# A change to a kernel

A Trainium2 kernel in Tile for eight cores. Each change is traced through the code before it is run; then its result is given, and at the end why.

## The inputs

From the reference program:

~~~python
kernel_name = 'mk_xattn_ffn_d1_seqx_r4_9a0e3e'
~~~

The reference program's inputs, by name, type and shape, before any split over the cores:

~~~text
x: bfloat16 [1, 2048, 256]
ctx_512: bfloat16 [1, 1601, 128]
L0_xattn_Wq: bfloat16 [256, 256]
L0_xattn_Wkv: bfloat16 [512, 128]
L0_xattn_Wo: bfloat16 [256, 256]
L0_ffn_kernel_router_DE: bfloat16 [256, 8]
L0_ffn_kernel_gating_EDF: bfloat16 [8, 256, 512]
L0_ffn_kernel_up_EDF: bfloat16 [8, 256, 512]
L0_ffn_kernel_down_EFD: bfloat16 [8, 512, 256]
~~~

## The kernel

This version passes the check below.

~~~python
import contextlib
import numpy as np
import concourse.bass as bass
from concourse import mybir
from concourse.masks import make_identity
from concourse.kernels.custom_comms.mesh import tile_mesh_allgather_device
F32 = mybir.dt.float32
BF = mybir.dt.bfloat16
ACT = mybir.ActivationFunctionType
ALU = mybir.AluOpType
T = 256
QB = 64
NB = T // QB
S = 1601
NJ = 12
E = 8
FF = 512
def input_shard_spec():
    return {"x": (None, ("core_a", "core_b", "hbm"), None)}
def _consts():
    c = np.zeros((128, 436), np.float32)
    p = np.arange(128)
    c[:, 0] = (p // 16) % 2 == 0
    c[:, 1] = (p // 16) % 2 == 1
    for h in range(8):
        c[:, 2 + h] = p // 16 == h
        c[:, 18 + 8 + h] = p // 16 == h
    for h in range(16):
        c[h, 34 + h % 2] = 1.0
        a = 164 + (h // 2) * 34 + (h % 2) * 17
        c[h, a:a + 17] = 1.0
    c[:, 36:164] = np.eye(128)
    return c
class _Buf:
    def __init__(self, pool):
        self.pool, self.users, self.left, self.t = pool, [], 0, None
class _Op:
    def __init__(self, eng, dur, fn, deps, p, acq, use, t):
        self.eng, self.dur, self.fn, self.p, self.acq, self.use, self.t = eng, dur, fn, p, acq, use, t
        self.deps = [d for d in deps if d is not None]
        self.outs, self.n, self.ready, self.end = [], len(self.deps), t, None
class _Sched:
    LAT = {("PE", "PE"): 0, ("DVE", "DVE"): 127, ("ACT", "ACT"): 30}
    def __init__(self, caps):
        self.caps, self.ops = dict(caps), []
    def op(self, eng, dur, fn, *deps, p=0.0, acq=None, use=(), t=0):
        o = _Op(eng, dur, fn, deps, p, acq, list(use), t)
        for d in o.deps:
            d.outs.append(o)
        for bf in o.use + ([acq] if acq else []):
            bf.users.append(o)
            bf.left += 1
        self.ops.append(o)
        return o
    def run(self):
        free = dict.fromkeys(("PE", "ACT", "DVE", "POOL"), 0)
        wait = {e: [o for o in self.ops if o.eng == e and o.n == 0] for e in free}
        now, running, order, todo = 0, [], [], len(self.ops)
        while todo or running:
            for e in free:
                if free[e] > now:
                    continue
                best = None
                for o in wait[e]:
                    if o.ready <= now and (o.acq is None or self.caps[o.acq.pool] > 0):
                        if best is None or o.p < best.p:
                            best = o
                if best is None:
                    continue
                wait[e].remove(best)
                if best.acq is not None:
                    self.caps[best.acq.pool] -= 1
                d = best.dur * (1.6 if e == "PE" and now < 7000 else 1)
                best.end = free[e] = now + d
                running.append(best)
                order.append(best)
                todo -= 1
            nxt = [o.end for o in running] + [o.ready for e in free for o in wait[e] if o.ready > now]
            assert nxt, "no operation can start"
            now = min(nxt)
            for o in [o for o in running if o.end <= now]:
                running.remove(o)
                for bf in o.use + ([o.acq] if o.acq else []):
                    bf.left -= 1
                    if bf.left == 0:
                        self.caps[bf.pool] += 1
                for c in o.outs:
                    c.n -= 1
                    c.ready = max(c.ready, o.end + self.LAT.get((o.eng, c.eng), 100))
                    if c.n == 0:
                        wait[c.eng].append(c)
        return order
def kernel(tc, ins, outs):
    nc = tc.nc
    x_d = ins["x"][0]
    z_d = ins["ctx_512"][0]
    wq_d, wkv_d, wo_d = ins["L0_xattn_Wq"], ins["L0_xattn_Wkv"], ins["L0_xattn_Wo"]
    wr_d = ins["L0_ffn_kernel_router_DE"]
    wg_d, wu_d, wd_d = (ins["L0_ffn_kernel_gating_EDF"], ins["L0_ffn_kernel_up_EDF"],
                        ins["L0_ffn_kernel_down_EFD"])
    out_d = outs[0][0]
    const_d = nc.inline_tensor(_consts(), name="kconsts")
    with contextlib.ExitStack() as st:
        cp = st.enter_context(tc.sbuf_pool(name="cp", bufs=1))
        wk = st.enter_context(tc.sbuf_pool(name="wk", bufs=2))
        ptp = st.enter_context(tc.sbuf_pool(name="ptp", bufs=12))
        ps_s = st.enter_context(tc.psum_pool(name="ps_s", bufs=2))
        ps_o = st.enter_context(tc.psum_pool(name="ps_o", bufs=1))
        ps_g = st.enter_context(tc.psum_pool(name="ps_g", bufs=2))
        ps_d = st.enter_context(tc.psum_pool(name="ps_d", bufs=1))
        ET = mybir.EngineType
        ordered = st.enter_context(contextlib.ExitStack())
        ordered.enter_context(tc.manual_schedule(engines={ET.PE, ET.Activation, ET.DVE}))
        sch = _Sched({"s": 2, "g": 2, "o": 1, "d": 1, "pt": 11})
        cur = [sch]
        def op(*a, **k):
            return cur[0].op(*a, **k)
        cst = cp.tile([128, 436], F32, name="cst")
        x_sb = cp.tile([128, 2, 256], BF, name="x_sb")
        z_sb = cp.tile([128, 13, 128], BF, name="z_sb")
        z64 = cp.tile([128, 128], BF, name="z64")
        wkv_sb = cp.tile([128, 4, 128], BF, name="wkv_sb")
        wq_sb = cp.tile([128, 2, 256], BF, name="wq_sb")
        wo_sb = cp.tile([128, 2, 256], BF, name="wo_sb")
        xr = x_d.rearrange("(t p) d -> p t d", p=128)
        wkvr = wkv_d.rearrange("(o p) l -> p o l", p=128)
        nc.sync.dma_start(out=x_sb[:, 0], in_=xr[:, 0])
        nc.scalar.dma_start(out=wkv_sb[:, 0], in_=wkvr[:, 0])
        nc.sync.dma_start(out=z_sb[:, 0:4, :], in_=z_d[0:512, :].rearrange("(p j) l -> p j l", p=128))
        nc.scalar.dma_start(out=wq_sb[:], in_=wq_d.rearrange("(o p) i -> p o i", p=128))
        nc.sync.dma_start(out=cst[:, 0:36], in_=const_d[:, 0:36])
        nc.sync.dma_start(out=z_sb[:, 4:12, :], in_=z_d[512:1536, :].rearrange("(p j) l -> p j l", p=128))
        nc.sync.dma_start(out=wkv_sb[:, 1:4], in_=wkvr[:, 1:4])
        nc.sync.dma_start(out=x_sb[:, 1], in_=xr[:, 1])
        nc.sync.dma_start(out=z64[0:64, :], in_=z_d[1536:1600, :])
        nc.sync.dma_start(out=z64[64:128, :], in_=z_d[1536:1600, :])
        nc.sync.dma_start(out=z_sb[0:1, 12, :], in_=z_d[1600:1601, :])
        nc.sync.dma_start(out=cst[:, 36:436], in_=const_d[:, 36:436])
        nc.sync.dma_start(out=wo_sb[:], in_=wo_d.rearrange("(o p) i -> p o i", p=128))
        x_res = cp.tile([64, NB, 256], BF, name="x_res")
        nc.sync.dma_start(out=x_res[:], in_=x_d.rearrange("(b p) d -> p b d", p=64))
        wr_b = cp.tile([128, 2, 8], BF, name="wr_b")
        nc.sync.dma_start(out=wr_b[:], in_=wr_d.rearrange("(k p) e -> p k e", p=128))
        wg = cp.tile([128, E, 2, FF], BF, name="wg")
        wu = cp.tile([128, E, 2, FF], BF, name="wu")
        wd = cp.tile([128, E, 4, 256], BF, name="wd")
        for e in range(E):
            nc.sync.dma_start(out=wg[:, e], in_=wg_d[e].rearrange("(k p) f -> p k f", p=128))
            nc.sync.dma_start(out=wu[:, e], in_=wu_d[e].rearrange("(k p) f -> p k f", p=128))
            nc.sync.dma_start(out=wd[:, e], in_=wd_d[e].rearrange("(f p) d -> p f d", p=128))
        vcopy = nc.vector.tensor_copy
        acopy = nc.scalar.copy
        def gbuf(shape, dt, name):
            return ps_g.tile(shape, dt, name=name, tag="g")
        def pe_evac(name, shape, dt, mm, evs, *deps, dur, p, t=0, pool="g", pe_p=None):
            bf = _Buf(pool)
            def go():
                bf.t = gbuf(shape, dt, name)
                mm(bf.t)
            m = op("PE", dur, go, *deps, p=p if pe_p is None else pe_p, acq=bf, t=t)
            return [op(e, d, (lambda f=f: f(bf.t)), m, p=pp, use=[bf]) for e, d, f, pp in evs]
        zz = cp.tile([128, 512], BF, name="zz")
        identb = cp.tile([128, 128], BF, name="identb")
        ident = cst[:, 36:164]
        nhalf = cp.tile([128, 2], F32, name="nhalf")
        onesb = cp.tile([128, 128], BF, name="onesb")
        tb = cp.tile([1, 1], F32, name="tb")
        V = cp.tile([128, NJ, 16, 17], BF, name="V")
        VL = cp.tile([128, 4, 2, 34], BF, name="VL")
        v1r = cp.tile([1, 16, 17], BF, name="v1r")
        Qp = [cp.tile([128, 2, T], BF, name=f"Qp{u}") for u in range(2)]
        Qz = [cp.tile([128, 4, 2, T], BF, name=f"Qz{u}") for u in range(2)]
        wr = cp.tile([128, 2, 8], F32, name="wr")
        o_zz = op("DVE", 280, lambda: nc.vector.memset(zz[:], 0.0), p=-9)
        op("ACT", 1400, lambda: nc.scalar.activation(tb[:], zz[0:1, 0:1], ACT.Exp), o_zz, p=-9, t=1400)
        o_id = op("POOL", 1700, lambda: make_identity(nc, identb[:]), p=-9)
        o_c = op("POOL", 170, lambda: (nc.gpsimd.memset(nhalf[:], -0.5), nc.gpsimd.memset(onesb[:], 1.0)), p=-8)
        o_qz0 = op("DVE", 1080, lambda: nc.vector.memset(Qz[0][:], 0.0), p=-8)
        def warm(n):
            dum = ps_d.tile([128, 512], F32, name="dum", tag="d")
            for _ in range(n):
                nc.tensor.matmul(dum[:], zz[:, 0:128], zz[:])
        op("PE", 1320, lambda: warm(5), o_zz, p=-9)
        xn = cp.tile([128, 2, 256], BF, name="xn")
        def ln1(t, arr, p):
            st1 = cp.tile([128, 6], F32, name=f"st1{t}")
            mv1 = cp.tile([128, 2], F32, name=f"mv1{t}")
            ve1 = cp.tile([128, 1], F32, name=f"ve1{t}")
            rs1 = cp.tile([128, 1], F32, name=f"rs1{t}")
            def f():
                nc.vector.bn_stats(st1[:], x_sb[:, t, :])
                nc.vector.bn_aggr(mv1[:], st1[:])
                nc.vector.tensor_scalar(ve1[:], mv1[:, 1:2], 1e-5, None, ALU.add)
            a = op("DVE", 740, f, p=p, t=arr)
            b = op("POOL", 505, lambda: nc.gpsimd.tensor_tensor(rs1[:], ve1[:], nhalf[:, 0:1], ALU.pow), a, o_c, p=-5)
            return op("DVE", 256, lambda: nc.vector.tensor_scalar(
                xn[:, t, :], x_sb[:, t, :], mv1[:, 0:1], rs1[:], ALU.subtract, ALU.mult), b, p=p)
        wkvT = cp.tile([128, 512], BF, name="wkvT")
        wqT = cp.tile([128, 2, 256], BF, name="wqT")
        zT = cp.tile([128, 13 * 128], BF, name="zT")
        zT1 = cp.tile([128, 1], BF, name="zT1")
        KT = [cp.tile([128, 13 * 128], BF, name=f"KT{u}") for u in range(2)]
        K1 = [cp.tile([128, 1], F32, name=f"K1{u}") for u in range(2)]
        xnT = cp.tile([128, 2, 256], BF, name="xnT")
        def tr4(src, n):
            def mm(ps):
                for i in range(n):
                    nc.tensor.transpose(ps[:, i * 128:(i + 1) * 128], src(i), identb[:])
            return mm
        def ztrans(c, eng, p, t):
            cp_ = acopy if eng == "ACT" else vcopy
            return pe_evac("pz", [128, 512], BF, tr4(lambda i: z_sb[:, 4 * c + i, :], 4),
                           [(eng, 478 if eng == "ACT" else 331, lambda ps: cp_(zT[:, c * 512:(c + 1) * 512], ps[:]), p)],
                           o_id, dur=264, p=p, t=t)[0]
        def kproj(u, c, eng, p, *deps):
            cp_ = acopy if eng == "ACT" else vcopy
            def mm(ps):
                nc.tensor.matmul(ps[:], wkvT[:, u * 128:(u + 1) * 128], zT[:, c * 512:(c + 1) * 512])
            return pe_evac("pk", [128, 512], F32, mm,
                           [(eng, 478 if eng == "ACT" else 598, lambda ps: cp_(KT[u][:, c * 512:(c + 1) * 512], ps[:]), p)],
                           *deps, dur=263, p=p)[0]
        def vproj(j0, p, *deps):
            def mm(ps):
                for i in range(2):
                    nc.tensor.matmul(ps[:, i, :], zT[:, (j0 + i) * 128:(j0 + i + 1) * 128], wkvT[:, 256:512])
            return pe_evac("pv", [128, 2, 256], F32, mm,
                           [("DVE", 598, lambda ps: vcopy(V[:, j0:j0 + 2, :, 0:16],
                                                          ps[:].rearrange("p i (h d) -> p i h d", d=16)), p)],
                           *deps, dur=263, p=p)[0]
        def xtrans(t, p, *deps):
            def mm(ps):
                for k in range(2):
                    nc.tensor.transpose(ps[:, k, :], xn[:, t, k * 128:(k + 1) * 128], identb[:])
            return pe_evac("px", [128, 2, 128], BF, mm,
                           [("DVE", 198, lambda ps: vcopy(xnT[:, :, t * 128:(t + 1) * 128], ps[:]), p)],
                           *deps, dur=132, p=p)[0]
        o_qz1 = op("POOL", 1735, lambda: nc.gpsimd.memset(Qz[1][:], 0.0), p=3)
        def qproj(u, t, p, *deps):
            ts = slice(t * 128, (t + 1) * 128)
            def mm(ps):
                for k in range(2):
                    nc.tensor.matmul(ps[:], wqT[:, k, u * 128:(u + 1) * 128], xnT[:, k, ts],
                                     start=(k == 0), stop=(k == 1))
            def ev(ps):
                for par in range(2):
                    nc.vector.tensor_scalar(Qp[u][:, par, ts], ps[:], cst[:, par:par + 1], None, ALU.mult)
            q = pe_evac("pqq", [128, 128], F32, mm, [("DVE", 516, ev, p)], *deps, dur=132, p=p)[0]
            def z():
                for g in range(4):
                    rs = slice(32 * g, 32 * g + 32)
                    nc.gpsimd.tensor_copy(Qz[u][rs, g, :, ts], Qp[u][rs, :, ts])
            return q, op("POOL", 1344, z, q, o_qz1 if u else o_qz0, p=t)
        J = -7.0
        o_xn0 = ln1(0, 2200, J)
        o_wk0 = pe_evac("pw", [128, 128], BF, tr4(lambda i: wkv_sb[:, 0, :], 1),
                        [("ACT", 158, lambda ps: acopy(wkvT[:, 0:128], ps[:]), J)], o_id, dur=66, p=J, t=2720)[0]
        o_z = [ztrans(0, "ACT", J, 3200)]
        o_xt0 = xtrans(0, J, o_xn0)
        def wq_mm(ps):
            for k in range(2):
                for o in range(2):
                    nc.tensor.transpose(ps[:, k, o * 128:(o + 1) * 128], wq_sb[:, o, k * 128:(k + 1) * 128], identb[:])
        o_wq = pe_evac("pq", [128, 2, 256], BF, wq_mm, [("DVE", 331, lambda ps: vcopy(wqT[:], ps[:]), J)],
                       o_id, dur=264, p=J, t=3650)[0]
        o_k = {(0, 0): kproj(0, 0, "ACT", J, o_wk0, o_z[0])}
        o_q = {(0, 0): qproj(0, 0, J, o_wq, o_xt0)}
        o_z.append(ztrans(1, "ACT", J + 1, 4700))
        jp = iter(range(1, 100))
        def nj():
            return 1 + next(jp) * 0.01
        o_k[0, 1] = kproj(0, 1, "DVE", J + 1, o_wk0, o_z[1])
        o_wkr = pe_evac("pwr", [128, 384], BF, tr4(lambda i: wkv_sb[:, i + 1, :], 3),
                        [("DVE", 265, lambda ps: vcopy(wkvT[:, 128:512], ps[:]), nj())], o_id, dur=198, p=nj(), t=5150)[0]
        o_z.append(ztrans(2, "DVE", nj(), 4700))
        o_k[0, 2] = kproj(0, 2, "DVE", nj(), o_wk0, o_z[2])
        o_q[1, 0] = qproj(1, 0, nj(), o_wq, o_xt0)
        o_k[1, 0] = kproj(1, 0, "DVE", nj(), o_wkr, o_z[0])
        o_v = {}
        o_v[0] = vproj(0, nj(), o_wkr, o_z[0])
        o_v[2] = vproj(2, nj(), o_wkr, o_z[0])
        o_k[1, 1] = kproj(1, 1, "DVE", nj(), o_wkr, o_z[1])
        o_v[4] = vproj(4, nj(), o_wkr, o_z[1])
        o_v[6] = vproj(6, nj(), o_wkr, o_z[1])
        o_k[1, 2] = kproj(1, 2, "DVE", nj(), o_wkr, o_z[2])
        o_v[8] = vproj(8, nj(), o_wkr, o_z[2])
        o_v[10] = vproj(10, nj(), o_wkr, o_z[2])
        o_vm = op("POOL", 848, lambda: nc.gpsimd.memset(V[:, :, :, 16:17], 1.0), p=1)
        def vlm():
            nc.gpsimd.memset(VL[:], 0.0)
            nc.gpsimd.memset(VL[0:64, :, 0, :].rearrange("p g (a c) -> p g a c", a=2)[:, :, :, 16:17], 1.0)
            nc.gpsimd.memset(VL[64:128, :, 1, :].rearrange("p g (a c) -> p g a c", a=2)[:, :, :, 16:17], 1.0)
            nc.gpsimd.memset(v1r[:], 1.0)
        o_vl = op("POOL", 600, vlm, p=2)
        o_wr = op("POOL", 136, lambda: nc.gpsimd.tensor_copy(wr[:], wr_b[:]), p=4, t=8200)
        woT = cp.tile([128, 2, 256], BF, name="woT")
        o_wo = []
        for o in range(2):
            wops = [cp.tile([128, 8, 16], BF, name=f"wop{o}{par}") for par in range(2)]
            def wcp(o=o, wops=wops):
                for par in range(2):
                    nc.gpsimd.tensor_copy(
                        wops[par][:], wo_sb[:, o, :].rearrange("p (r a d) -> p r a d", a=2, d=16)[:, :, par, :])
            c = op("POOL", 460, wcp, p=5, t=7700)
            def womm(ps, wops=wops):
                for par in range(2):
                    nc.tensor.transpose(ps[:, par, :], wops[par][:].rearrange("p r d -> p (r d)"), identb[:])
            o_wo.append(pe_evac("pw2", [128, 2, 128], BF, womm,
                                [("DVE", 198, lambda ps, o=o: vcopy(woT[:, :, o * 128:(o + 1) * 128], ps[:]), 3)],
                                c, o_id, dur=132, p=3)[0])
        V1 = cp.tile([16, 272], BF, name="V1")
        P1 = cp.tile([16, NB, 2, QB], BF, name="P1")
        kbs = [cp.tile([128, 16], BF, name=f"kb{u}") for u in range(2)]
        def lt_mm(ps):
            nc.tensor.transpose(ps[:, 0:128], z64[:], identb[:])
            nc.tensor.transpose(ps[:, 128:129], z_sb[0:1, 12, :], identb[0:1, 0:1])
        def lt_ev(ps):
            vcopy(zT[:, 1536:1664], ps[:, 0:128])
            vcopy(zT1[:], ps[:, 128:129])
        o_lt = pe_evac("pz3", [128, 256], BF, lt_mm, [("DVE", 200, lt_ev, nj())], o_id, dur=176, p=nj(), t=6300)[0]
        o_lk = []
        for u in range(2):
            def lk_mm(ps, u=u):
                nc.tensor.matmul(ps[:, 0:64], wkvT[:, u * 128:(u + 1) * 128], zT[:, 1536:1600])
                nc.tensor.matmul(ps[:, 64:65], wkvT[:, u * 128:(u + 1) * 128], zT1[:])
            def lk_ev(ps, u=u):
                vcopy(KT[u][:, 1536:1600], ps[:, 0:64])
                vcopy(K1[u][:], ps[:, 64:65])
                nc.vector.tensor_scalar(kbs[u][:], cst[:, 2 + 16 * u:18 + 16 * u], K1[u][:], None, ALU.mult)
            o_lk.append(pe_evac("pk3", [128, 65], F32, lk_mm, [("DVE", 470, lk_ev, nj())], o_lt, o_wkr, dur=70, p=nj())[0])
        def lv_mm(ps):
            nc.tensor.matmul(ps[:], zT[:, 1536:1664], wkvT[:, 256:512])
        def lv_ev(ps):
            for u in range(2):
                sl = slice(64 * u, 64 * u + 64)
                for a in range(2):
                    vcopy(VL[sl, :, u, 17 * a:17 * a + 16],
                          ps[sl, 128 * u:128 * u + 128].rearrange("p (g a d) -> p g a d", a=2, d=16)[:, :, a, :])
        o_lv = pe_evac("pv3", [128, 256], F32, lv_mm, [("DVE", 520, lv_ev, nj())], o_lt, o_wkr, o_vl, dur=131, p=nj())[0]
        o_v1r = pe_evac("pv1", [1, 256], F32, lambda ps: nc.tensor.matmul(ps[:], zT1[:], wkvT[:, 256:512]),
                        [("DVE", 390, lambda ps: vcopy(v1r[:, :, 0:16], ps[:].rearrange("p (h d) -> p h d", d=16)), nj())],
                        o_lt, o_wkr, o_vl, dur=180, p=nj())[0]
        o_v1 = pe_evac("pv1b", [16, 272], F32,
                       lambda ps: nc.tensor.matmul(ps[:], onesb[0:1, 0:16], v1r[:].rearrange("p h d -> p (h d)")),
                       [("DVE", 400, lambda ps: nc.vector.tensor_tensor(V1[:], ps[:], cst[0:16, 164:436], ALU.mult), 3)],
                       o_v1r, o_c, dur=200, p=3)[0]
        o_xt1 = xtrans(1, 3, ln1(1, 5600, 3))
        for u in range(2):
            o_q[u, 1] = qproj(u, 1, 3, o_wq, o_xt1)
        p1 = cp.tile([16, T], F32, name="p1")
        def k1_mm(ps):
            n = 0
            for u in range(2):
                for par in range(2):
                    nc.tensor.matmul(ps[:], kbs[u][:], Qp[u][:, par, :], start=(n == 0), stop=(n == 3))
                    n += 1
        o_p1e = pe_evac("ps1", [16, 256], F32, k1_mm,
                        [("ACT", 264, lambda ps: nc.scalar.activation(p1[:], ps[:], ACT.Exp, scale=0.25), 0)],
                        *o_lk, *[o_q[u, t][0] for u in range(2) for t in range(2)], dur=540, p=3)[0]
        def p1_ev():
            for par in range(2):
                nc.vector.tensor_scalar(P1[:, :, par, :], p1[:].rearrange("p (b q) -> p b q", b=NB),
                                        cst[0:16, 34 + par:35 + par], None, ALU.mult)
        o_p1 = op("DVE", 400, p1_ev, o_p1e, p=3)
        slots = [(b, s) for b in range(NB) for s in range(25)]
        banks = [(k, g) for k in range(25) for g in (0, 2, 1, 3)]
        tiles = [banks[i:i + 2] for i in range(0, 100, 2)]
        N_T = len(tiles)
        def scores(tl, mode, ps):
            for i in range(4):
                for bi, (k, g) in enumerate(tl):
                    b, s = slots[4 * k + i]
                    rows = {32: slice(32 * g, 32 * g + 32), 64: slice(64 * (g // 2), 64 * (g // 2) + 64),
                            128: slice(0, 128)}[mode]
                    r0 = rows.start
                    cols = slice(b * QB, (b + 1) * QB)
                    for u, keys, po in ([(s // 12, slice(s % 12 * 128, s % 12 * 128 + 128), 0)] if s < 24 else
                                        [(0, slice(1536, 1600), 0), (1, slice(1536, 1600), 64)]):
                        rhs = Qp[u][rows, :, cols] if mode == 32 else Qz[u][rows, g, :, cols]
                        nk = keys.stop - keys.start
                        nc.tensor.matmul(ps[po:po + nk, bi, i], KT[u][rows, keys], rhs, tile_position=(r0, po))
        o_exp, b_pt = [], []
        for ti, tl in enumerate(tiles):
            mode = 32 if ti < 4 else (128 if 13 <= ti < 22 else 64)
            bs, bp = _Buf("s"), _Buf("pt")
            deps, left = set(), 0
            for k, g in tl:
                for i in range(4):
                    b, s = slots[4 * k + i]
                    for u in ([s // 12] if s < 24 else [0, 1]):
                        q = o_q[u, b // 2]
                        deps |= {q[0] if mode == 32 else q[1], o_k[u, s % 12 // 4] if s < 24 else o_lk[u]}
                    left += s == 24
            def go(tl=tl, mode=mode, bs=bs):
                bs.t = ps_s.tile([128, 2, 4, 2, 64], F32, name="ps", tag="s")
                scores(tl, mode, bs.t)
            so = op("PE", (528 if mode == 128 else 373) + 55 * left, go, *deps, p=0 + ti * 0.001, acq=bs)
            def ex(bs=bs, bp=bp):
                bp.t = ptp.tile([128, 2, 4, 128], BF, name="ptile")
                nc.scalar.activation(bp.t[:].rearrange("p a b c -> p (a b c)"),
                                     bs.t[:].rearrange("p a b c d -> p (a b c d)"), ACT.Exp, scale=0.25)
            o_exp.append(op("ACT", 904, ex, so, p=2 + ti * 0.001, acq=bp, use=[bs]))
            b_pt.append(bp)
        o_bufs = [_Buf("o") for _ in range(NB)]
        o_av = {b: [] for b in range(NB)}
        for ti, tl in enumerate(tiles):
            per = {}
            for bi, (k, g) in enumerate(tl):
                for i in range(4):
                    b, s = slots[4 * k + i]
                    per.setdefault(b, []).append((s, g, bi, i))
            for b, items in per.items():
                deps = {o_exp[ti], o_vm}
                for s, g, bi, i in items:
                    deps.add(o_lv if s == 24 else o_v[s % 12 // 2 * 2])
                first = not o_av[b]
                def go(b=b, items=items, ti=ti, first=first):
                    if first:
                        o_bufs[b].t = ps_o.tile([128, 8, 34], F32, name="o_ps", tag="o")
                    o = o_bufs[b].t
                    for s, g, bi, i in items:
                        pslot = b_pt[ti].t[:, bi, i, :]
                        if s < 24:
                            u, j = divmod(s, 12)
                            pr = 4 * u + g
                            nc.tensor.matmul(o[:, pr, :], pslot,
                                             V[:, j, 2 * pr:2 * pr + 2, :].rearrange("p a c -> p (a c)"),
                                             start=first, stop=False, skip_group_check=True)
                            first = False
                        else:
                            nc.tensor.matmul(o[:].rearrange("p (u g) c -> p u g c", u=2)[:, :, g, :], pslot,
                                             VL[:, g, :, :], start=False, stop=False, skip_group_check=True)
                o_av[b].append(op("PE", 26 * len(items), go, *deps, *o_av[b][:1], p=20 + ti * 0.01,
                                  acq=o_bufs[b] if first else None,
                                  use=[b_pt[ti]] + ([] if first else [o_bufs[b]])))
        every = [cp.tile([64, 8, 258 if b == NB - 1 else 256], BF, name=f"every{b}") for b in range(NB)]
        rall = cp.tile([128, NB, 8], F32, name="rall")
        rcl = cp.tile([128, NB * 8], F32, name="rcl")
        rok = cp.tile([128, NB * 8], BF, name="rok")
        nok = cp.tile([64, 1], F32, name="nok")
        C = -3.0
        def chain(b, o_in=None):
            last = b == NB - 1
            t_ = {}
            def wt(name, shape, dt, bufs=2):
                if name not in t_:
                    t_[name] = wk.tile(shape, dt, name=name, bufs=bufs)
                return t_[name]
            def fin_o():
                nc.tensor.matmul(o_bufs[b].t[:].rearrange("p r c -> p (r c)"), P1[:, b].rearrange("p a q -> p (a q)"),
                                 V1[:], start=False, stop=True, skip_group_check=True)
            x = o_in or op("PE", 140, fin_o, *o_av[b], o_p1, o_v1, p=C, use=[o_bufs[b]])
            def norm():
                r, on, o = rall[:, b], wt("on", [128, 8, 16], F32), o_bufs[b].t
                for a in range(2):
                    sl = slice(64 * a, 64 * a + 64)
                    nc.vector.reciprocal(r[sl, :], o[sl, :, 17 * a + 16])
                for a in range(2):
                    sl = slice(64 * a, 64 * a + 64)
                    nc.vector.tensor_tensor(on[sl, :, :], o[sl, :, 17 * a:17 * a + 16],
                                            r[sl, :].unsqueeze(2).to_broadcast([64, 8, 16]), ALU.mult)
            x = op("DVE", 680, norm, x, p=C, use=[o_bufs[b]])
            fl = None
            if last and o_in is None:
                rf = rall[:].rearrange("p b r -> p (b r)")
                def safe():
                    nc.vector.tensor_scalar(rcl[:], rf, 1e19, 1e20, ALU.max, ALU.min)
                    nc.vector.tensor_tensor(rok[:], rcl[:], rf, ALU.is_equal)
                fl = op("DVE", 330, safe, x, p=4)
                fl = pe_evac("pfl", [64, NB * 8], F32, lambda ps: nc.tensor.matmul(ps[:], onesb[:, 0:64], rok[:]),
                             [("DVE", 130, lambda ps: nc.vector.tensor_reduce(
                                 nok[:], ps[:], mybir.AxisListType.X, ALU.add), 1)], fl, dur=90, p=1)[0]
            def pt_mm(ps):
                nc.tensor.transpose(ps[:], t_["on"][:].rearrange("p r d -> p (r d)"), ident)
            def pt_ev(ps):
                oT = wt("oT", [128, 2, 128], BF)
                vcopy(oT[:, 0, :], ps[:])
                nc.vector.tensor_tensor(oT[:, 1, :], ps[:], oT[:, 0, :], ALU.subtract)
            x = pe_evac("pt", [128, 128], F32, pt_mm, [("DVE", 527, pt_ev, C)], x, dur=131, p=C)[0]
            def wo_mm(ps):
                n = 0
                for hl in range(2):
                    for a in range(2):
                        nc.tensor.matmul(ps[:], t_["oT"][:, hl, 64 * a:64 * a + 64], woT[:, a, :],
                                         start=(n == 0), stop=(n == 3))
                        n += 1
            def wo_ev(ps):
                x1 = wt("x1", [64, 256], F32, 4)
                st2, mv2, ve2 = wt("st2", [64, 6], F32), wt("mv2", [64, 2], F32), wt("ve2", [64, 1], F32)
                nc.vector.tensor_tensor(x1[:], ps[:], x_res[:, b, :], ALU.add)
                nc.vector.bn_stats(st2[:], x1[:])
                nc.vector.bn_aggr(mv2[:], st2[:])
                nc.vector.tensor_scalar(ve2[:], mv2[:, 1:2], 1e-5, None, ALU.add)
            x = pe_evac("pw3", [64, 256], F32, wo_mm, [("DVE", 1200, wo_ev, C)], x, *o_wo, dur=530, p=C)[0]
            x = op("POOL", 505, lambda: nc.gpsimd.tensor_tensor(
                wt("rs2", [64, 1], F32)[:], t_["ve2"][:], nhalf[0:64, 0:1], ALU.pow), x, o_c, p=C)
            x = op("DVE", 323, lambda: nc.vector.tensor_scalar(
                wt("xn2", [64, 256], F32)[:], t_["x1"][:], t_["mv2"][:, 0:1], t_["rs2"][:], ALU.subtract, ALU.mult), x, p=C)
            def px_mm(ps):
                for k in range(2):
                    nc.tensor.transpose(ps[:, k, :], t_["xn2"][:, k * 128:(k + 1) * 128], cst[0:64, 36:100])
            x, xb = pe_evac("px2", [128, 2, 64], F32, px_mm,
                            [("DVE", 198, lambda ps: vcopy(wt("xT", [128, 2, 64], F32)[:], ps[:]), C - 0.1),
                             ("DVE", 198, lambda ps: vcopy(wt("xTb", [128, 2, 64], BF, 4)[:], ps[:]), C)],
                            x, dur=132, p=C)
            def pr_mm(ps):
                for k in range(2):
                    nc.tensor.matmul(ps[:], t_["xT"][:, k, :], wr[:, k, :], start=(k == 0), stop=(k == 1))
            def r1(ps):
                nc.vector.max(wt("m8", [64, 8], F32)[:], ps[:])
                nc.vector.tensor_scalar(wt("nm", [64, 1], F32)[:], t_["m8"][:, 0:1], -0.5, None, ALU.mult)
                vcopy(wt("lg", [64, 8], F32)[:], ps[:])
            x = pe_evac("pr", [64, 8], F32, pr_mm, [("DVE", 345, r1, C)], x, o_wr, dur=250, p=C)[0]
            x = op("ACT", 130, lambda: nc.scalar.activation(
                wt("te", [64, 8], F32)[:], t_["lg"][:], ACT.Tanh, scale=0.5, bias=t_["nm"][:]), x, p=-1)
            def r2():
                td, pe, sm, p8 = (wt("td", [64, 8], F32), wt("pe", [64, 8], F32), wt("sm", [64, 1], F32),
                                  wt("p8", [64, 8], F32))
                nc.vector.tensor_scalar(td[:], t_["te"][:], -1.0, 1.0, ALU.mult, ALU.add)
                nc.vector.reciprocal(td[:], td[:])
                nc.vector.scalar_tensor_tensor(pe[:], t_["te"][:], 1.0, td[:], ALU.add, ALU.mult, accum_out=sm[:])
                nc.vector.max(p8[:], pe[:])
                nc.vector.reciprocal(sm[:], sm[:])
                nc.vector.scalar_tensor_tensor(wt("dp", [64, 1], F32)[:], p8[:, 0:1], p8[:, 1:2], sm[:],
                                               ALU.subtract, ALU.mult)
            x = op("DVE", 1180, r2, x, p=C)
            x = op("ACT", 94, lambda: nc.scalar.activation(
                wt("t2", [64, 2], F32)[:, 0:1], t_["dp"][:], ACT.Tanh, scale=0.5), x, p=-1)
            def r3():
                f = 1.0 if last else 0.5
                t2, wa, wb, w = t_["t2"], wt("wa", [64, 8], F32), wt("wb", [64, 8], F32), wt("w", [64, 8], BF)
                nc.vector.tensor_scalar(t2[:, 1:2], t2[:, 0:1], -0.5 * f, 0.5 * f, ALU.mult, ALU.add)
                nc.vector.tensor_scalar(wa[:], t_["lg"][:], t_["m8"][:, 0:1], t2[:, 0:1], ALU.is_ge, ALU.mult)
                nc.vector.tensor_scalar(wb[:], t_["lg"][:], t_["m8"][:, 1:2], t2[:, 1:2], ALU.is_ge, ALU.mult)
                nc.vector.scalar_tensor_tensor(w[:], wa[:], f, wb[:], ALU.mult, ALU.add)
            x = op("DVE", 850, r3, x, p=C)
            x = op("DVE" if last else "POOL", 602 if last else 995, lambda: (nc.vector if last else nc.gpsimd).tensor_tensor(
                wt("wdg", [64, 8, 64], BF)[:], identb[0:64, 0:64].unsqueeze(1).to_broadcast([64, 8, 64]),
                t_["w"][:].unsqueeze(2).to_broadcast([64, 8, 64]), ALU.mult), x, p=C)
            def xw_ev(k):
                def f(ps):
                    nc.vector.tensor_tensor(wt("xw", [128, 2, 8, 64], BF, 4)[:, k], ps[:],
                                            t_["xTb"][:, k, :].unsqueeze(1).to_broadcast([128, 8, 64]), ALU.mult)
                return f
            xws = pe_evac("pwb", [128, 8, 64], F32, lambda ps: nc.tensor.matmul(
                ps[:].rearrange("p e t -> p (e t)"), onesb[0:64, :], t_["wdg"][:].rearrange("p e t -> p (e t)")),
                [("DVE", 602, xw_ev(0), C), ("DVE", 602, xw_ev(1), C)], x, xb, dur=263, p=C)
            bd = _Buf("d")
            F = 30 + 5 * b
            prev, sh, o_down = [], {}, []
            for e in range(E):
                if last and e % 8 in (0, 1, 2, 3, 6, 7):
                    new = e % 2 == 0
                    bg = sh.setdefault(e // 2, _Buf("s"))
                else:
                    new, bg = True, _Buf("g")
                h = {}
                def pg(bg=bg, e=e):
                    return bg.t[:, e % 2].rearrange("p (a f) c q -> p a (f c) q", a=2) if bg.pool == "s" else bg.t
                def gate(e=e, bg=bg, new=new, pg=pg):
                    if new:
                        bg.t = (ps_s.tile([128, 2, 4, 2, 64], F32, name="pg3", tag="s") if bg.pool == "s" else
                                gbuf([128, 2, 4, 64], F32, "pg"))
                    for f in range(4):
                        for k in range(2):
                            nc.tensor.matmul(pg()[:, 0, f, :], wg[:, e, k, f * 128:(f + 1) * 128], t_["xTb"][:, k, :],
                                             start=(k == 0), stop=(k == 1))
                def up(e=e, pg=pg):
                    for f in range(4):
                        for k in range(2):
                            nc.tensor.matmul(pg()[:, 1, f, :], wu[:, e, k, f * 128:(f + 1) * 128],
                                             t_["xw"][:, k, e, :], start=(k == 0), stop=(k == 1))
                def act(h=h, pg=pg):
                    h["th"] = wk.tile([128, 4, 64], F32, name="th", bufs=6)
                    if last:
                        nc.scalar.activation(h["th"][:], pg()[:, 0], ACT.Silu)
                    else:
                        nc.scalar.activation(h["th"][:], pg()[:, 0], ACT.Tanh, scale=0.5)
                def prod(h=h, pg=pg):
                    a = h["th"]
                    if not last:
                        a = wk.tile([128, 4, 64], F32, name="a")
                        nc.vector.scalar_tensor_tensor(a[:], h["th"][:], 1.0, pg()[:, 0], ALU.add, ALU.mult)
                    h["h"] = wk.tile([128, 4, 64], BF, name="h", bufs=8)
                    nc.vector.tensor_tensor(h["h"][:], a[:], pg()[:, 1], ALU.mult)
                def down(e=e, h=h):
                    if e == 0:
                        bd.t = ps_d.tile([128, 2, 64], F32, name="pd", tag="d")
                    for dd in range(2):
                        for f in range(4):
                            nc.tensor.matmul(bd.t[:, dd, :], wd[:, e, f, dd * 128:(dd + 1) * 128], h["h"][:, f, :],
                                             start=(e == 0 and f == 0 and dd == 0), stop=(e == E - 1 and f == 3),
                                             skip_group_check=True)
                gdeps = [xb] + ([] if last else xws) + ([o_exp[-1]] if last else []) + ([] if new else [prev[-1]])
                og = op("PE", 264, gate, *gdeps, p=F + 2 + e * 0.01, acq=bg if new else None, use=[] if new else [bg])
                prev.append(og)
                ou = op("PE", 264, up, og, *xws, p=F + 1 + e * 0.01, use=[bg])
                oa = op("ACT", 264, act, og, ou if not last else None, p=1 if not last else 3, use=[bg])
                oh = op("DVE", 335 if last else 800, prod, oa, ou, p=5, use=[bg])
                o_down.append(op("PE", 264, down, oh, *o_down[:1], p=F + e * 0.01,
                                 acq=bd if e == 0 else None, use=[] if e == 0 else [bd]))
            x = op("DVE", 198, lambda: vcopy(wt("ds", [128, 2, 64], F32)[:], bd.t[:]), *o_down, p=C + 0.5, use=[bd])
            def pf_mm(ps):
                for dd in range(2):
                    nc.tensor.transpose(ps[:, dd * 128:(dd + 1) * 128], t_["ds"][:, dd, :], ident)
            def pf_ev(ps):
                n = 258 if last else 256
                Y = wt(f"Y{n}", [64, n], BF)
                if last:
                    nc.vector.tensor_scalar(Y[:, 256:258], nok[:].to_broadcast([64, 2]), -1.0, 128.0 * NB * 8,
                                            ALU.mult, ALU.add)
                nc.vector.tensor_tensor(Y[:, 0:256], ps[:], t_["x1"][:], ALU.add)
                tile_mesh_allgather_device(tc, every[b][:], Y[:], "R p f -> S p R f", replica_groups=[list(range(8))])
                nc.sync.dma_start(out=out_d.rearrange("(r b p) d -> b p r d", r=8, p=64)[b], in_=every[b][:, :, 0:256])
            pe_evac("pf", [64, 256], F32, pf_mm, [("DVE", 335, pf_ev, C + 0.5)], x, fl, dur=264, p=C + 0.5)
        for b in range(NB):
            chain(b)
        for o in sch.run():
            o.fn()
        ordered.close()
        bad = cp.tile([1, 1], F32, name="bad")
        badi = cp.tile([1, 1], mybir.dt.int32, name="badi")
        nc.vector.tensor_reduce(bad[:], every[NB - 1][0:1, :, 256], mybir.AxisListType.X, ALU.max)
        nc.vector.tensor_scalar(badi[:], bad[:], 1.0, None, ALU.min)
        flag = nc.values_load(badi[0:1, 0:1], min_val=0, max_val=1)
        VS = cp.tile([65, 16, 17], BF, name="VS")
        with tc.If(flag > 0):
            for u in range(2):
                vcopy(KT[u][:, 1600:1601], K1[u][:])
            vcopy(zT[:, 1600:1601], zT1[:])
            pv = gbuf([65, 256], F32, "pvs")
            nc.tensor.matmul(pv[:], zT[:, 1536:1601], wkvT[:, 256:512])
            vcopy(VS[:, :, 0:16], pv[:].rearrange("p (h d) -> p h d", d=16))
            nc.vector.memset(VS[:, :, 16:17], 1.0)
            for b in range(NB):
                cols = slice(b * QB, (b + 1) * QB)
                o = ps_o.tile([128, 8, 34], F32, name="o_ps", tag="o")
                for pr in range(8):
                    u, g = divmod(pr, 4)
                    qs = wk.tile([128, 128], BF, name="qs")
                    vcopy(qs[:].rearrange("p (a q) -> p a q", a=2), Qz[u][:, g, :, cols])
                    m2 = wk.tile([128, 2], F32, name="m2")
                    for c in range(2):
                        n = 1024 if c == 0 else 577
                        ps = ps_s.tile([128, 1024], F32, name="pm", tag="s")
                        for k0 in range(0, n, 512):
                            k1 = min(k0 + 512, n)
                            nc.tensor.matmul(ps[:, k0:k1], qs[:], KT[u][:, c * 1024 + k0:c * 1024 + k1])
                        nc.vector.reduce_max(m2[:, c:c + 1], ps[:, 0:n], mybir.AxisListType.X)
                    m = wk.tile([128, 1], F32, name="m")
                    mh = wk.tile([128, 1], BF, name="mh")
                    ml = wk.tile([128, 1], F32, name="ml")
                    mhf = wk.tile([128, 1], F32, name="mhf")
                    nc.vector.tensor_tensor(m[:], m2[:, 0:1], m2[:, 1:2], ALU.max)
                    vcopy(mh[:], m[:])
                    vcopy(mhf[:], mh[:])
                    nc.vector.tensor_tensor(ml[:], m[:], mhf[:], ALU.subtract)
                    dg = wk.tile([128, 2, 128], BF, name="dg")
                    nc.vector.tensor_scalar(dg[:, 0], ident, mhf[:], -1.0, ALU.mult, ALU.mult)
                    nc.vector.tensor_scalar(dg[:, 1], ident, ml[:], -1.0, ALU.mult, ALU.mult)
                    for js in (range(0, 8), range(8, 13)):
                        ps = ps_s.tile([128, 8, 128], F32, name="pse", tag="s")
                        pt = ptp.tile([128, 8, 128], BF, name="ptile")
                        for i, j in enumerate(js):
                            nk = 128 if j < NJ else 65
                            nc.tensor.matmul(ps[0:nk, i], KT[u][:, j * 128:j * 128 + nk], qs[:], start=True, stop=False)
                            for d in range(2):
                                nc.tensor.matmul(ps[0:nk, i], onesb[:, 0:nk], dg[:, d], start=False, stop=(d == 1))
                        nf = sum(j < NJ for j in js)
                        nc.scalar.activation(pt[:, 0:nf], ps[:, 0:nf], ACT.Exp, scale=0.25)
                        if nf < len(js):
                            nc.scalar.activation(pt[0:65, nf], ps[0:65, nf], ACT.Exp, scale=0.25)
                        for i, j in enumerate(js):
                            vs = V[:, j, 2 * pr:2 * pr + 2, :] if j < NJ else VS[:, 2 * pr:2 * pr + 2, :]
                            nc.tensor.matmul(o[:, pr, :], pt[0:128 if j < NJ else 65, i],
                                             vs.rearrange("p a c -> p (a c)"), start=(pr == 0 and j == 0),
                                             stop=(pr == 7 and j == NJ), skip_group_check=True)
                o_bufs[b].t = o
                cur[0] = _Sched({})
                chain(b, op("DVE", 0, lambda: None))
                for q in cur[0].ops:
                    q.fn()
~~~

## The check

Each version is built for the chip and then run in the instruction-level simulator with its race detector on. The run must end, and the outputs must be finite and agree with the reference within bounds. A version can fail by a data race, a semaphore race, a deadlock, NaN or inf, wrong values, a read of memory that it has not written, or a refusal by the build. The simulator fills memory that was never written with NaN and refuses most reads of bytes that still belong to an earlier tile. Tile gives a tile its slot at its first write; tiles of one tag take their slots in the order in which the code first writes them, while other ready work may be reordered; a deadlock over slots is found when the kernel is built.

## Change 1, to the kernel above

~~~diff
--- before.py
+++ after.py
@@ -53,7 +53,7 @@
         self.ops.append(o)
         return o
     def run(self):
-        free = dict.fromkeys(("PE", "ACT", "DVE", "POOL"), 0)
+        free = dict.fromkeys(("PE", "ACT", "DVE", "POOL", "GATHER"), 0)
         wait = {e: [o for o in self.ops if o.eng == e and o.n == 0] for e in free}
         now, running, order, todo = 0, [], [], len(self.ops)
         while todo or running:
@@ -432,7 +432,11 @@
                 o_av[b].append(op("PE", 26 * len(items), go, *deps, *o_av[b][:1], p=20 + ti * 0.01,
                                   acq=o_bufs[b] if first else None,
                                   use=[b_pt[ti]] + ([] if first else [o_bufs[b]])))
-        every = [cp.tile([64, 8, 258 if b == NB - 1 else 256], BF, name=f"every{b}") for b in range(NB)]
+        every = [cp.tile([64, 8, 256], BF, name=f"every{b}") for b in range(NB)]
+        unsafe = cp.tile([64, 2], BF, name="unsafe")
+        unsafes = cp.tile([64, 8, 2], BF, name="unsafes")
+        bad = cp.tile([1, 1], F32, name="bad")
+        badi = cp.tile([1, 1], mybir.dt.int32, name="badi")
         rall = cp.tile([128, NB, 8], F32, name="rall")
         rcl = cp.tile([128, NB * 8], F32, name="rcl")
         rok = cp.tile([128, NB * 8], BF, name="rok")
@@ -459,16 +463,25 @@
                     nc.vector.tensor_tensor(on[sl, :, :], o[sl, :, 17 * a:17 * a + 16],
                                             r[sl, :].unsqueeze(2).to_broadcast([64, 8, 16]), ALU.mult)
             x = op("DVE", 680, norm, x, p=C, use=[o_bufs[b]])
-            fl = None
             if last and o_in is None:
                 rf = rall[:].rearrange("p b r -> p (b r)")
                 def safe():
                     nc.vector.tensor_scalar(rcl[:], rf, 1e19, 1e20, ALU.max, ALU.min)
                     nc.vector.tensor_tensor(rok[:], rcl[:], rf, ALU.is_equal)
+                def share(ps):
+                    nc.vector.tensor_reduce(nok[:], ps[:], mybir.AxisListType.X, ALU.add)
+                    nc.vector.tensor_scalar(unsafe[:], nok[:].to_broadcast([64, 2]), -1.0, 128.0 * NB * 8,
+                                            ALU.mult, ALU.add)
+                    tile_mesh_allgather_device(tc, unsafes[:], unsafe[:], "R p f -> S p R f",
+                                               replica_groups=[list(range(8))])
                 fl = op("DVE", 330, safe, x, p=4)
                 fl = pe_evac("pfl", [64, NB * 8], F32, lambda ps: nc.tensor.matmul(ps[:], onesb[:, 0:64], rok[:]),
-                             [("DVE", 130, lambda ps: nc.vector.tensor_reduce(
-                                 nok[:], ps[:], mybir.AxisListType.X, ALU.add), 1)], fl, dur=90, p=1)[0]
+                             [("DVE", 330, share, 1)], fl, dur=90, p=1)[0]
+                ga = op("GATHER", 6000, lambda: None, fl)
+                def count():
+                    nc.vector.tensor_reduce(bad[:], unsafes[0:1, :, 0], mybir.AxisListType.X, ALU.max)
+                    nc.vector.tensor_scalar(badi[:], bad[:], 1.0, None, ALU.min)
+                op("DVE", 350, count, ga, p=8)
             def pt_mm(ps):
                 nc.tensor.transpose(ps[:], t_["on"][:].rearrange("p r d -> p (r d)"), ident)
             def pt_ev(ps):
@@ -570,7 +583,7 @@
                             nc.tensor.matmul(pg()[:, 1, f, :], wu[:, e, k, f * 128:(f + 1) * 128],
                                              t_["xw"][:, k, e, :], start=(k == 0), stop=(k == 1))
                 def act(h=h, pg=pg):
-                    h["th"] = wk.tile([128, 4, 64], F32, name="th", bufs=6)
+                    h["th"] = wk.tile([128, 4, 64], F32, name="th", bufs=10)
                     if last:
                         nc.scalar.activation(h["th"][:], pg()[:, 0], ACT.Silu)
                     else:
@@ -580,7 +593,7 @@
                     if not last:
                         a = wk.tile([128, 4, 64], F32, name="a")
                         nc.vector.scalar_tensor_tensor(a[:], h["th"][:], 1.0, pg()[:, 0], ALU.add, ALU.mult)
-                    h["h"] = wk.tile([128, 4, 64], BF, name="h", bufs=8)
+                    h["h"] = wk.tile([128, 4, 64], BF, name="h", bufs=20)
                     nc.vector.tensor_tensor(h["h"][:], a[:], pg()[:, 1], ALU.mult)
                 def down(e=e, h=h):
                     if e == 0:
@@ -603,24 +616,16 @@
                 for dd in range(2):
                     nc.tensor.transpose(ps[:, dd * 128:(dd + 1) * 128], t_["ds"][:, dd, :], ident)
             def pf_ev(ps):
-                n = 258 if last else 256
-                Y = wt(f"Y{n}", [64, n], BF)
-                if last:
-                    nc.vector.tensor_scalar(Y[:, 256:258], nok[:].to_broadcast([64, 2]), -1.0, 128.0 * NB * 8,
-                                            ALU.mult, ALU.add)
-                nc.vector.tensor_tensor(Y[:, 0:256], ps[:], t_["x1"][:], ALU.add)
+                Y = wt("Y", [64, 256], BF)
+                nc.vector.tensor_tensor(Y[:], ps[:], t_["x1"][:], ALU.add)
                 tile_mesh_allgather_device(tc, every[b][:], Y[:], "R p f -> S p R f", replica_groups=[list(range(8))])
-                nc.sync.dma_start(out=out_d.rearrange("(r b p) d -> b p r d", r=8, p=64)[b], in_=every[b][:, :, 0:256])
-            pe_evac("pf", [64, 256], F32, pf_mm, [("DVE", 335, pf_ev, C + 0.5)], x, fl, dur=264, p=C + 0.5)
+                nc.sync.dma_start(out=out_d.rearrange("(r b p) d -> b p r d", r=8, p=64)[b], in_=every[b][:])
+            pe_evac("pf", [64, 256], F32, pf_mm, [("DVE", 335, pf_ev, C + 0.5)], x, dur=264, p=C + 0.5)
         for b in range(NB):
             chain(b)
         for o in sch.run():
             o.fn()
         ordered.close()
-        bad = cp.tile([1, 1], F32, name="bad")
-        badi = cp.tile([1, 1], mybir.dt.int32, name="badi")
-        nc.vector.tensor_reduce(bad[:], every[NB - 1][0:1, :, 256], mybir.AxisListType.X, ALU.max)
-        nc.vector.tensor_scalar(badi[:], bad[:], 1.0, None, ALU.min)
         flag = nc.values_load(badi[0:1, 0:1], min_val=0, max_val=1)
         VS = cp.tile([65, 16, 17], BF, name="VS")
         with tc.If(flag > 0):
~~~

### Trace

1. The hunks in order.
   - `free` gains the key "GATHER".
   - `every[NB-1]` shrinks from 258 to 256 columns. New `cp` tiles are `unsafe` [64,2] and `unsafes` [64,8,2]; `bad` and `badi` move up from after `ordered.close()`.
   - `fl = None` goes. `share` reduces, forms the flag and gathers it. `ga` is a modelled delay, and `count` makes `badi` on DVE.
   - `th` goes from 6 to 10 buffers and `h` from 8 to 20.
   - `pf_ev` loses the flag columns, uses one tag "Y", and "pf" loses its dependency `fl`.
   - The reductions after `ordered.close()` go. `values_load` stays.

2. Does the list scheduler accept the new engine? `wait` is built from `free`, so `wait["GATHER"]` exists. `ga` starts with n=1 and enters `wait[c.eng]` when `fl` ends. Its `acq` is None and its fn emits nothing. After 6000 modelled units plus the default latency of 100, `count` becomes ready on DVE. `LAT.get(..., 100)` covers the new pairs, so the loop terminates.

3. Is the flag complete before `share` sends it? `safe` writes `rok` after chain 3's `norm`. The four `norm` operations fill `rall[:, b]` one by one, and chain 3 can reach `norm` only with the "o" bank. Capacity "o" is 1, so chain 3's first AV operation acquires it after chain 2's `norm` released it, and so on back to chain 0. All 32 columns of `rall` are therefore written. The matmul gives 128 in each of 32 columns, and `nok` = 4096. Then `unsafe` = -4096 + 4096 = 0 when all is well. A miss gives a positive integer, which bf16 rounding cannot turn into zero.

4. Are the new operands legal? `share` uses `nok[:].to_broadcast([64, 2])`, a `tensor_scalar` on DVE into SBUF bf16, with one PSUM input in the reduction before it. `count` reads [1,8] at a stride of 2 bf16 elements, element aligned, into fp32, then converts to int32. These are the removed instructions with new addresses. The gather shapes fit "R p f -> S p R f": R=8, p=64, f=2 gives [64,8,2]. The body of `tile_mesh_allgather_device` is not printed, so any minimum row size there cannot be read; four bytes per row is a small DMA, which the Trainium skill describes as slow, not illegal.

5. Who writes `unsafes` before `count` reads it? Only the gather inside `share`. `ga` emits no instruction, so its 6000 is not synchronisation: a slower gather must be covered by the tile dependency. `count` reads `unsafes`, a tile passed as the gather's output, exactly as the out DMA reads `every[b][:]` after its gather with no printed wait. The modelled edge share → ga → count fixes the code order, and the tile access history supplies the wait. The read at `unsafes[0:1, :, 0]` covers all eight ranks.

6. Can `count` hang DVE? DVE order is fixed, so it blocks later DVE work until eight cores have sent. Every core issues `share` before `count` in its own DVE order, and the instructions of the gather are emitted before `count` too. A local cycle would need the gather to depend on something behind `count`; its input `unsafe` depends only on `nok`. Every core runs one program and hence one order of gathers. No cycle follows; only a stall.

7. Do `th` and `h` hold up under the new order? Each `act` result keeps its PSUM buffer until `oh`, since `oh` has `use=[bg]`. Capacities are g=2 and s=2 with two experts per s buffer, so at most 6 `th` tiles await `prod`; 10 slots suffice in any modelled order. For `h`, PE prefers `down` at F over `up` at F+1 and `gate` at F+2, so a ready down of a chain precedes its own later ups. More than 20 pending `h` would need over two full chains of them waiting for a `down`. DVE frees the single "d" bank with `ds` at p=-2.5, ahead of every `prod` at 5. That is very unlikely.

8. In the four scheduled chains, tag "Y" now has four writes in two slots. Y(2) waits for the send of Y(0), and Y(3) for Y(1). Those sends depend on values already written, so DVE waits but is not in a ring. Previously the 256-wide tag already reused a slot at its third write.

9. Space: `th` adds 4 × 1024 bytes and `h` adds 12 × 512, 10 KiB in all. Weights take 49152, `every` 16384, other `cp` about 50800, `ptp` 24576, and `wk` about 48600 (`xw` 8192, `th` 10240, `h` 10240, `x1` 4096, the rest smaller). The sum is near 189500 against about 212992 usable. About 23 KB remain.

10. What did the removed flag columns order? `values_load` formerly came after the last gather. Now it may precede it, and the If may be entered while `every[3]` is still arriving. When untaken, the out DMA still depends on its own gather. When taken, the fallback rewrites `every[b]` and the output rows through the same tiles, so the later writes are ordered behind earlier accesses by tile tracking. `badi` is the maximum over all ranks, so every core takes the same branch.

11. Does the fallback chain still build? With `o_in` set, the `safe` block is skipped, and `fl` is no longer named in "pf", so no undefined name is reached. `pf_ev` fills all 256 columns of `Y`, and `every[b][:]` matches the [64,8,256] out view.

12. Is a PSUM bank misused by `share`? The "pfl" tile is read only by the reduction; the gather reads SBUF `unsafe`. Releasing the buffer at the end of `share` is safe.

13. Weighing: the riskiest new access is the read of `unsafes[0:1, :, 0]` after a remote write. It is closed by the gather call naming `unsafes[:]` as its tile output, emitted before `count`. The residual risks are slot deadlock under the reshuffled order and the unseen gather body with a 4-byte row. Neither is shown to fail, so the forecast is a pass.

Verdict before the run: it passes the check (chance of passing: 82 in 100).

### Result

The version passed the check.

## Why change 1 passed

A near version deadlocked:

~~~text
concourse.bass_interp.DeadlockException: Deadlock detected!
Tile h_2607 (needed by I-2608, InstTensorTensor from kernel.py::597) is waiting for a slot of tag 'h' (without tag= or offset=, a tile's tag is its name) of pool 'wk' (bufs=8); all of that tag's slots are held by h_2350, h_2381, h_2453, h_2484, h_2517, h_2540, h_2563, h_2586.
If the tiles on a line above must be live at the same time, raise bufs= for their tag or give some of them another tag.
Core 0, ins I-2619, InstMatmult from kernel.py::603 deadlocked waiting for instruction I-2608, InstTensorTensor from kernel.py::597 to complete in instruction I-2619
[cut]
~~~

From that version to this one:

~~~diff
--- before.py
+++ after.py
@@ -584,5 +584,5 @@
                                              t_["xw"][:, k, e, :], start=(k == 0), stop=(k == 1))
                 def act(h=h, pg=pg):
-                    h["th"] = wk.tile([128, 4, 64], F32, name="th", bufs=6)
+                    h["th"] = wk.tile([128, 4, 64], F32, name="th", bufs=10)
                     if last:
                         nc.scalar.activation(h["th"][:], pg()[:, 0], ACT.Silu)
@@ -594,5 +594,5 @@
                         a = wk.tile([128, 4, 64], F32, name="a")
                         nc.vector.scalar_tensor_tensor(a[:], h["th"][:], 1.0, pg()[:, 0], ALU.add, ALU.mult)
-                    h["h"] = wk.tile([128, 4, 64], BF, name="h", bufs=8)
+                    h["h"] = wk.tile([128, 4, 64], BF, name="h", bufs=20)
                     nc.vector.tensor_tensor(h["h"][:], a[:], pg()[:, 1], ALU.mult)
                 def down(e=e, h=h):
~~~

The change turns a DVE reduction into the longer `share`, adds `count` to DVE's fixed order and frees "pf" from `fl`, so the list scheduler's order of `prod` and `down` shifts. The place most easily broken is the slot count of tag "h". `_Sched` tracks only the pools "s", "g", "o", "d" and "pt", so nothing in it limits how many `h` tiles wait for a `down`. That bound is `h["h"] = wk.tile([128, 4, 64], BF, name="h", bufs=20)`.

The near version differs only in `bufs=6` for `th` and `bufs=8` for `h`. Its message has eight `h` tiles holding every slot while a ninth, `h_2607`, waits in `InstTensorTensor`, the multiply of `prod`. A matmul, I-2619, waits for that multiply. Its line, 603, is the matmul of `down`, so PE stands at the `down` of `h_2607`; the downs that would free the held tiles come behind it. PE and DVE are under `manual_schedule`, so neither order can yield, and the ring closes. The rule, from the message: tiles that must be live together need as many slots. Twenty slots let the ninth be written. The printed part of the message does not mention `th`, and by step 7's count six `th` slots suffice; no run with only one of the two raises is shown.

The flag itself holds because the gather writes `unsafes[:]` and `count` reads that tile, so the dependency follows the bytes, not the modelled 6000.

On a chip. No chip run of this version is shown, and a pass in the simulator leaves that open.

The trace in hindsight. The forecast was right. Step 7 met the deciding tag but closed it loosely: "more than 20 pending `h` would need over two full chains" counts 20 / 8 = 2.5 chains correctly, yet "very unlikely" is a guess, not a run of the schedule; the near version shows that the order needs at least nine live at once. Its claim that a ready `down` goes first is rightly limited to one chain; since F = 30 + 5b, an earlier chain's gates and ups go before a later chain's ready `down`, which the step does not count. Step 10 rests on tile tracking and step 4 on the unprinted gather body. The pass settles the slot doubt, the 4-byte gather in the simulator and the DVE stall. Step 9's sum is an estimate; the build accepted the space. Step 3 is false for ordinary values: `safe` clamps with 1e19 and 1e20, so a reciprocal below 1e19 is raised to 1e19, differs from `rf` and counts as a miss. The 128 per column holds only for reciprocals from 1e19 to 1e20; with ordinary sums `unsafe` is 4096 and the If is taken, so the pass does not show the untaken arm.

To carry over. When a change adds or moves operations in a list-scheduled kernel with fixed engine orders, recount the live tiles of each tag that the scheduler does not model against its `bufs`.
